# A change to a kernel

A Trainium2 kernel in raw Bass. Each change is traced through the code before it is run; then its result is given, and at the end why.

## The inputs

From the reference program:

~~~python
kernel_name = 'mk_conv_preact_d2_conv_nchw768_r2_e7c208'
~~~

The reference program's inputs, by name, type and shape:

~~~text
x: float32 [16, 384, 32, 32]
L0_conv_offset: float32 [48, 2]
~~~

## The kernel

This version passes the check below. Parts that the changes do not touch are left out, as marked.

~~~python
import numpy as np
import concourse.bass as bass
from concourse import mybir
from contextlib import ExitStack
FP32 = mybir.dt.float32
FP16 = mybir.dt.float16
INT32 = mybir.dt.int32
ALU = mybir.AluOpType
ACT = mybir.ActivationFunctionType
AX = mybir.AxisListType
BATCH, CHANNELS, HEIGHT, WIDTH = 16, 384, 32, 32
PIXELS = HEIGHT * WIDTH
OFFSETS = 48
BIND = CHANNELS // OFFSETS
PX_SCALE = 64.0
CT = CHANNELS // 128
GROUP = CHANNELS // 32
EPS = 1e-5
TARGET = 512
ROUND = 12582912.0
FAR = 31.5
HALF_SCALE = 256.0
RING = 12
EXTRA = BATCH - RING
DEEP = 3
EARLY = 2
FAST = 9
TAPS_X, TAPS_Y = WIDTH, 6
MORE_LINKS = 33
CHUNKS = 8
LATE_PATCH = {4: (0, 1), 5: (2,), 6: (3,), 7: (4, 5)}
SUM_PAIRS = [(a, b) for a in range(CT) for b in range(CT) if abs(a - b) <= 1]
CLUSTER = 8
CLUSTERS = OFFSETS // CLUSTER
SP_CLUSTERS, ACT_CLUSTERS = (0, 5, 2), (4, 1, 3)
BY_TILE = (0, BATCH - 2, BATCH - 1)
G_IOTA, G_DX, G_DY, G_NEAR = 0, 48, 83, 92
G_ROW = G_NEAR + 44
G_COL = G_ROW + CHUNKS
G_SPAN = G_COL + 1
G_INSIDE = G_SPAN + WIDTH + 2
G_EYE = G_INSIDE + WIDTH + 2
G_SUM = G_EYE + 128
G_HAD = G_SUM + 128 * len(SUM_PAIRS)
G_END = G_HAD + 128
SPLIT = (1, 2)
HELD = {1: 4, 2: 3}
PLUS, MINUS, PLUS_TWO, MINUS_TWO = range(4)
def geometry_constants():
    g = np.zeros((128, G_END), np.float32)
    p = np.arange(128)
    yi, xi = p // WIDTH, p % WIDTH
    g[:, G_IOTA:G_IOTA + OFFSETS] = np.arange(OFFSETS)
    g[:, G_DX:G_DX + 32] = xi[:, None] - np.arange(32)[None]
    g[:, G_DX + 32:G_DX + 35] = [-1, 0, 1]
    g[:, G_DY:G_DY + 6] = yi[:, None] - np.arange(6)[None] + 1
    g[:, G_DY + 6:G_DY + 9] = [-1, 0, 1]
    g[:, G_NEAR:G_NEAR + 44] = np.abs(g[:, G_DX:G_DX + 44]) <= 1
    g[:, G_ROW:G_ROW + CHUNKS] = 4 * np.arange(CHUNKS)[None] + yi[:, None]
    g[:, G_COL] = xi
    g[:, G_SPAN:G_INSIDE] = np.arange(-1, WIDTH + 1)
    g[:, G_INSIDE + 1:G_INSIDE + 1 + WIDTH] = 1
    g[:, G_EYE:G_EYE + 128] = np.eye(128)
    for n, (a, b) in enumerate(SUM_PAIRS):
        g[:, G_SUM + 128 * n:G_SUM + 128 * (n + 1)] = (128 * b + p[:, None]) // GROUP == (128 * a + p[None]) // GROUP
    g[:, G_HAD:G_HAD + 128] = hadamard()
    return g
def hadamard():
    h = np.array([[1.0]], np.float32)
    while h.shape[0] < 128:
        h = np.block([[h, h], [h, -h]])
    return h
def hadamard_constants():
    h = hadamard() / HALF_SCALE
    return np.concatenate([h, -h, 2 * h, -2 * h], axis=1).astype(np.float16)
def place_of(i):
    return (i - EXTRA) % RING
def blocks_in(u):
    return (FAST - u + DEEP - 1) // DEEP
def build(nc, x_pad, offset, geo, had, out):
    ds = bass.ds
    x1_rows = nc.dram_tensor("x1_rows", [CHANNELS, BATCH * PIXELS], FP32).ap()
    stat_rows = nc.dram_tensor("stat_rows", [CHANNELS, BATCH * 2], FP32).ap()
    gn_rows = nc.dram_tensor("gn_rows", [CHANNELS, BATCH * 2], FP32).ap()
    x_bcp = x_pad[:, PIXELS:PIXELS + CHANNELS * PIXELS].rearrange("b (t c n) -> b c t n", t=CT, c=128)
    out_v = out.rearrange("b (t c) h w -> b c t (h w)", t=CT)
    ctx = ExitStack()
    with ctx:
        def sb(name, shape, dt=FP32):
            return ctx.enter_context(nc.sbuf_tensor(name, shape, dt))
        def sem(name):
            return ctx.enter_context(nc.semaphore(name))
        ring = sb("ring", [128, CT, RING, PIXELS])
        blk = sb("blk", [128, 2 * DEEP, PIXELS])
        other_a = sb("other_a", [128, PIXELS])
        parts = sb("parts", [128, 6, 2, PIXELS], FP16)
        geo_sb = sb("geo_sb", [128, G_END])
# ... lines 98 to 101 left out
        rank = sb("rank", [128, OFFSETS])
        scrap = sb("scrap", [128, 4])
        count_f = sb("count_f", [128, 1])
        count_i = sb("count_i", [128, 1], INT32)
        sel = sb("sel", [128, FAST, 5])
        norm = sb("norm", [128, FAST, 2])
        view = sb("view", [128, FAST, CHUNKS + 1])
        place = sb("place", [128, FAST, 3], INT32)
        rows = sb("rows", [128, OFFSETS + CLUSTERS], INT32)
        halfstat = sb("halfstat", [128, 4, CT - 1, 2, 6])
        pivot = sb("pivot", [128, BATCH])
        sums = sb("sums", [128, 2, BATCH])
# ... lines 114 to 118 left out
        blk_half = sb("blk_half", [128, DEEP, 2, 6])
        blk_stat = sb("blk_stat", [128, DEEP, 2])
        early = parts[:, :, :, :].rearrange("p a b c -> p (a b c)").bitcast(FP32)
        wide = early[:, 0:OFFSETS * OFFSETS]
        flip = early[:, 0:2 * PIXELS].rearrange("p (u j c) -> p u j c", u=2, c=128)
        conv_w = early[:, OFFSETS * OFFSETS:OFFSETS * OFFSETS + FAST * TAPS_Y * TAPS_X]\
            .rearrange("p (k y x) -> p k y x", k=FAST, y=TAPS_Y)
        spare = OFFSETS * OFFSETS + FAST * TAPS_Y * TAPS_X
        px = early[:, spare:spare + 5 * OFFSETS].rearrange("p (v f) -> p v f", v=5)
        spare += 5 * OFFSETS
        wk = early[:, spare:spare + 6 * OFFSETS].rearrange("p (v f) -> p v f", v=6)
        spare += 6 * OFFSETS
# ... lines 131 to 141 left out
        ps = [ctx.enter_context(nc.psum_tensor(f"ps{n}", [128, 2, 512], FP32)) for n in range(4)]
        load_done = [sem(f"load_done{n}") for n in range(4)]
        const_in = sem("const_in")
# ... lines 145 to 147 left out
        rank_done = sem("rank_done")
# ... lines 149 to 169 left out
        blk_out = [sem(f"blk_out{u}") for u in range(DEEP)]
# ... lines 171 to 178 left out
        reload_done = sem("reload_done")
        patch_done = sem("patch_done")
        late_patch_done = sem("late_patch_done")
# ... lines 182 to 193 left out
        more_convolved = sem("more_convolved")
        more_ready = sem("more_ready")
        more_out = sem("more_out")
        more_patched = sem("more_patched")
        block = ctx.enter_context(nc.Block())
        def bc(ap, shape):
            return ap.broadcast_to(shape)
        def scaled(n, t):
            return blk[:, 2 * (t - 1) + n % 2, :]
        spare_parts = blk[:, 4, :].bitcast(FP16).rearrange("p (a n) -> p a n", a=2)
        def part_of(n, t, part):
            if t == 1:
                return parts[:, n % HELD[1], part, :]
            if n % HELD[2] == 2:
                return spare_parts[:, part, :]
            return parts[:, HELD[1] + n % HELD[2], part, :]
        def low(eng, n, t):
            eng.wait_ge(high_done[t], n + 1)
            eng.tensor_tensor(part_of(n, t, 1), scaled(n, t), part_of(n, t, 0), ALU.subtract).then_inc(low_done[t], 1)
        def patch(eng, clusters, first, count, signal, ready=None):
            def row_of(n):
                return eng.value_load(rows[0:1, n:n + 1], min_val=0, max_val=CHANNELS - BIND)
            def fetch(f, row):
                tile, part = BIND * f // 128, BIND * f % 128
                eng.dma_start(ring[part:part + BIND, tile, 0:count, :],
                              x1_rows[ds(row, BIND), first * PIXELS:(first + count) * PIXELS]
                              .rearrange("c (b n) -> c b n", n=PIXELS)).then_inc(signal, 16)
            at = {}
            if ready is not None and first:
                at = {n: row_of(n) for cluster in clusters for n in (OFFSETS + cluster, *range(CLUSTER * cluster, CLUSTER * (cluster + 1)))}
            for cluster in clusters:
                members = range(CLUSTER * cluster, CLUSTER * (cluster + 1))
                if ready is None:
                    for f in members:
                        fetch(f, row_of(f))
                else:
                    with eng.If((at[OFFSETS + cluster] if at else row_of(OFFSETS + cluster)) < FAST * BIND):
                        rows_of = [at[f] if at else row_of(f) for f in members]
                        for f, row in zip(members, rows_of):
                            with eng.If(row < FAST * BIND):
                                ready()
                                fetch(f, row)
        def fast_blocks_out(eng):
            for u in range(DEEP):
                eng.wait_ge(blk_out[u], 32 * blocks_in(u))
        def patch_kept(eng, clusters, active):
            with eng.If(active > FAST):
                eng.wait_ge(more_out, 32 * (OFFSETS - FAST))
                fast_blocks_out(eng)
                patch(eng, clusters, EXTRA, RING, more_patched)
                eng.wait_ge(more_patched, 16 * OFFSETS)
            patch(eng, clusters, EXTRA, RING, patch_done, lambda: fast_blocks_out(eng))
        def fetch_gn(eng, k):
            at = eng.value_load(place[0:1, k, 0:1], min_val=0, max_val=CHANNELS - BIND)
            eng.dma_start(blk_gn[:, k, :], gn_rows[ds(at, BIND), :].rearrange("c (b k) -> b c k", k=2)).then_inc(gn_in[k], 16)
        @block.sync
        def _(sp):
            sp.dma_start(off_sb[:, :], bc(offset.rearrange("(a f) k -> a (f k)", a=1), [128, 2 * OFFSETS])).then_inc(const_in, 16)
            sp.dma_start(geo_sb[:, :], geo).then_inc(const_in, 16)
            sp.dma_start(had_sb[:, :, :], had.rearrange("p (s n) -> p s n", s=4)).then_inc(const_in, 16)
            def fetch_shifted(k):
                at = sp.value_load(place[0:1, k, 2:3], min_val=1, max_val=PIXELS * (CHANNELS - BIND + 2) - 1)
                if k >= DEEP:
                    sp.wait_ge(flipped, k - DEEP + 1)
                sp.dma_start(blk[:, DEEP + k % DEEP, :],
                             x_pad[:, ds(at, BIND * PIXELS)].rearrange("b (c n) -> b c n", c=BIND)).then_inc(shift_in[k % DEEP], 16)
            def fetch_plain(k):
                at = sp.value_load(place[0:1, k, 1:2], min_val=PIXELS, max_val=PIXELS * (CHANNELS - BIND + 1))
                if k >= DEEP:
                    sp.wait_ge(blk_out[k % DEEP], 32 * (k // DEEP))
                sp.dma_start(blk[:, k % DEEP, :],
                             x_pad[:, ds(at, BIND * PIXELS)].rearrange("b (c n) -> b c n", c=BIND)).then_inc(x_in[k % DEEP], 16)
            for i in range(BATCH):
                if i >= 4:
                    sp.wait_ge(load_done[i % 4], 16 * (i // 4))
                if i >= RING:
                    sp.wait_ge(stat_done, i - RING + 1)
                    sp.wait_ge(sum_stat_done, i - RING + 1)
                sp.dma_start(ring[:, :, place_of(i), :], x_bcp[i]).then_inc(load_done[i % 4], 16)
                if i == RING - 1:
                    sp.wait_ge(place_done, 1)
# ... lines 275 to 280 left out
            sp.wait_ge(gn_done, 1)
            sp.dma_start(gn_rows.rearrange("(t c) n -> c t n", t=CT), gn[:, :, :, :].rearrange("c t b k -> c t (b k)")).then_inc(gn_out, 16)
            sp.wait_ge(gn_out, 16)
            for k in range(EARLY):
# ... lines 285 to 290 left out
            active = sp.value_load(count_i[0:1, 0:1], min_val=0, max_val=OFFSETS)
            with sp.If(active > FAST):
                for u in range(DEEP):
                    sp.wait_ge(blk_out[u], 32 * blocks_in(u))
                with sp.Fori(FAST, OFFSETS) as k:
                    m = k - FAST
                    sp.wait_ge(more_placed, 1)
# ... lines 298 to 300 left out
                    s_at = sp.value_load(place[0:1, 0, 2:3], min_val=1, max_val=PIXELS * (CHANNELS - BIND + 2) - 1)
                    sp.dma_start(blk[:, 0, :], x_pad[:, ds(x_at, BIND * PIXELS)].rearrange("b (c n) -> b c n", c=BIND)).then_inc(more_in, 16)
                    sp.dma_start(blk[:, DEEP, :], x_pad[:, ds(s_at, BIND * PIXELS)].rearrange("b (c n) -> b c n", c=BIND)).then_inc(more_in, 16)
                    sp.dma_start(blk_gn[:, 0, :], gn_rows[ds(c_at, BIND), :].rearrange("c (b k) -> b c k", k=2)).then_inc(more_in, 16)
                    sp.wait_ge(more_ready, m + 1)
                    sp.dma_start(x1_rows[ds(k * BIND, BIND), :].rearrange("c (b n) -> b c n", b=BATCH), blk[:, 0, :]).then_inc(more_out, 16)
                    sp.dma_start(stat_rows[ds(c_at, BIND), :].rearrange("c (b k) -> b c k", k=2), blk_stat[:, 0, :]).then_inc(more_out, 16)
            def stored(n):
                return 16 * sum(CT if i in BY_TILE else 1 for i in range(n % 2, n + 1, 2))
            def store(n):
                i = n + EXTRA
                if n >= 2:
                    sp.wait_ge(store_done[n % 2], stored(n - 2))
                if n in BY_TILE:
                    for t in (2, 0, 1):
                        sp.wait_ge(result_done[t], n + 1)
                        sp.dma_start(out_v[i % BATCH][:, t, :], ring[:, t, place_of(i), :]).then_inc(store_done[n % 2], 16)
                else:
                    for t in (2, 0, 1):
                        sp.wait_ge(result_done[t], n + 1)
                    sp.dma_start(out_v[i % BATCH], ring[:, :, place_of(i), :]).then_inc(store_done[n % 2], 16)
            def reload(j):
                sp.wait_ge(store_done[j % 2], stored(j))
                sp.dma_start(ring[:, :, j, :], x_bcp[j]).then_inc(reload_done, 16)
            patch_kept(sp, SP_CLUSTERS, active)
            for n in range(BATCH):
                if n in (1, EXTRA):
                    reload(n - 1)
                store(n)
                if 1 < n < EXTRA:
                    reload(n - 1)
                if n in LATE_PATCH:
                    if n == min(LATE_PATCH):
                        with sp.If(active > FAST):
                            sp.wait_ge(reload_done, 16 * EXTRA)
                            patch(sp, range(CLUSTERS), 0, EXTRA, more_patched)
                            sp.wait_ge(more_patched, 16 * 2 * OFFSETS)
                    patch(sp, LATE_PATCH[n], 0, EXTRA, late_patch_done, lambda: sp.wait_ge(reload_done, 16 * EXTRA))
            for n in range(BATCH - 2, BATCH):
                sp.wait_ge(store_done[n % 2], stored(n))
        @block.gpsimd
        def _(pool):
            def leave(k, u):
                c_at = pool.value_load(place[0:1, k, 0:1], min_val=0, max_val=CHANNELS - BIND)
                pool.wait_ge(x1_done, k + 1)
                pool.dma_start(x1_rows[BIND * k:BIND * (k + 1), :].rearrange("c (b n) -> b c n", b=BATCH), blk[:, u, :]).then_inc(blk_out[u], 16)
                pool.wait_ge(blk_stat_done, k + 1)
                pool.dma_start(stat_rows[ds(c_at, BIND), :].rearrange("c (b k) -> b c k", k=2), blk_stat[:, u, :]).then_inc(blk_out[u], 16)
            image = [128, HEIGHT, WIDTH]
            for k in range(EARLY):
                pool.wait_ge(slope_ready, k + 1)
                pool.tensor_tensor(aside[k].rearrange("p (y x) -> p y x", y=HEIGHT),
                                   bc(share[:, k, 1, :].rearrange("p (y o) -> p y o", o=1), image),
                                   bc(share[:, k, 0, :].rearrange("p (o x) -> p o x", o=1), image), ALU.mult).then_inc(mean_share, 1)
            pool.wait_ge(rank_done, 1)
            pool.wait_ge(place_done, 1)
            pool.wait_ge(stat_out, 16)
            for k in range(FAST):
                leave(k, k % DEEP)
            active = pool.value_load(count_i[0:1, 0:1], min_val=0, max_val=OFFSETS)
            fast_blocks_out(pool)
            with pool.If(active > FAST):
                pool.wait_ge(more_out, 32 * (OFFSETS - FAST))
            pool.dma_start(stat[:, :, :, :].rearrange("p t b k -> p t (b k)"),
                          stat_rows.rearrange("(t c) n -> c t n", t=CT)).then_inc(stat_patched, 16)
        @block.scalar
        def _(act):
            act.wait_ge(exp_in, 1)
            act.activation(taps[:, :, :], taps[:, :, :], ACT.Exp, scale=-2.0).then_inc(exp_done, 1)
            for i in range(BATCH):
# ... lines 371 to 380 left out
                if 0 <= k < EARLY:
                    act.wait_ge(conv_w_done, 1)
                    act.wait_ge(flipped, k + 1)
                    for j in range(CHUNKS):
                        last = act.activation(flip[:, k, j, :], ps[k][:, j // 4, 128 * (j % 4):128 * (j % 4 + 1)],
                                              ACT.Copy, scale=view[:, k, j:j + 1])
                    last.then_inc(flip_masked, 1)
            act.wait_ge(std_in, 1)
            act.activation(tmp[:, 1, :, :], tmp[:, 1, :, :], ACT.Sqrt).then_inc(std_done, 1)
            def centre(k, u):
                act.wait_ge(shift_in[u], 16 * (k // DEEP + 1))
                act.wait_ge(gn_in[k], 16)
                act.activation(blk[:, DEEP + u, :], blk[:, DEEP + u, :], ACT.Identity,
                               bias=blk_gn[:, k, 0:1], scale=1.0).then_inc(centred, 1)
            act.wait_ge(gn_done, 1)
            act.dma_start(stat_rows.rearrange("(t c) n -> c t n", t=CT), stat[:, :, :, :].rearrange("c t b k -> c t (b k)")).then_inc(stat_out, 16)
            act.wait_ge(gn_out, 16)
            for k in range(EARLY, DEEP + EARLY):
# ... lines 399 to 407 left out
                    act.wait_ge(more_in, 48 * m + 48)
                    act.activation(blk[:, DEEP, :], blk[:, DEEP, :], ACT.Identity,
                                   bias=blk_gn[:, 0, 0:1], scale=1.0).then_inc(more_centred, 1)
            patch_kept(act, ACT_CLUSTERS, active)
            act.wait_ge(std_in, 2)
            act.activation(tmp[:, 1, :, :], tmp[:, 1, :, :], ACT.Sqrt).then_inc(std_done, 1)
            act.wait_ge(gn_done, 2)
            def weigh_first(n):
                if n >= 2:
                    act.wait_ge(product_done[2], n - 1)
                act.activation(first_w[:, n % 2, :], geo_sb[:, G_HAD:G_HAD + 128], ACT.Copy,
                               scale=gn[:, 0, (n + EXTRA) % BATCH, 0:1]).then_inc(first_w_done, 1)
            def normalise(n, t):
                i = n + EXTRA
                if n >= 2:
                    act.wait_ge(low_done[t], n - 1)
                act.activation(scaled(n, t), ring[:, t, place_of(i), :], ACT.Identity,
                               bias=gn[:, t, i % BATCH, 1:2], scale=gn[:, t, i % BATCH, 0:1]).then_inc(xn_done[t], 1)
            def high(n, t):
                if n >= HELD[t]:
                    act.wait_ge(product_done[1 if t == 1 else 0], n - HELD[t] + 1)
                act.wait_ge(xn_done[t], n + 1)
                act.activation(part_of(n, t, 0), scaled(n, t), ACT.Copy).then_inc(high_done[t], 1)
            act.wait_ge(patch_done, 16 * FAST)
            for n in range(BATCH):
                if n == RING:
                    act.wait_ge(late_patch_done, 16 * FAST)
                weigh_first(n)
                for t in SPLIT:
                    normalise(n, t)
                for t in SPLIT:
                    high(n, t)
        @block.tensor
        def _(pe):
            pe.wait_ge(const_in, 48)
            def group_sums(count, bank, values):
                pe.wait_ge(sum_in, count)
                for n, (a, b) in enumerate(SUM_PAIRS):
                    rhs = values(b)
                    width = rhs.shape[-1]
                    last = pe.matmul(ps[0][:, bank, width * a:width * (a + 1)],
                                     geo_sb[:, G_SUM + 128 * n:G_SUM + 128 * (n + 1)], rhs,
                                     start=(n == 0), stop=(n == len(SUM_PAIRS) - 1))
                last.then_inc(sum_done, 1)
            eye = geo_sb[:, G_EYE:G_EYE + 128]
            def transpose_block(pixels, shifted):
                for j in range(CHUNKS):
                    last = pe.transpose(pixels[:, j // 4, 128 * (j % 4):128 * (j % 4 + 1)],
                                        shifted[:, 128 * j:128 * (j + 1)], eye)
                return last
# ... lines 458 to 470 left out
            def transposes(k):
                if k < EARLY:
                    pe.wait_ge(shift_in[k], 16)
                else:
                    pe.wait_ge(centred, k - EARLY + 1)
                if k >= 2:
                    pe.wait_ge(flip_masked, k - 1)
                transpose_block(ps[k % 2], blk[:, DEEP + k % DEEP, :]).then_inc(flipped, 1)
            def convolve(k):
                pe.wait_ge(flip_masked, k + 1)
                if 2 <= k < 2 + EARLY:
                    pe.wait_ge(partial_done, k - 1)
                elif k >= 2:
                    pe.wait_ge(x1_done, k - 1)
                convolve_block(ps[2 + k % 2], flip[:, k % 2], conv_w[:, k]).then_inc(convolved, 1)
# ... lines 486 to 494 left out
            for k in range(EARLY, FAST):
                if k + 1 < FAST:
                    transposes(k + 1)
                convolve(k)
            pe.wait_ge(rank_done, 1)
            active = pe.value_load(count_i[0:1, 0:1], min_val=0, max_val=OFFSETS)
            with pe.If(active > FAST):
                pe.wait_ge(x1_done, FAST)
                with pe.Fori(FAST, OFFSETS) as k:
                    m = k - FAST
                    pe.wait_ge(more_centred, m + 1)
                    transpose_block(ps[0], blk[:, DEEP, :]).then_inc(more_flipped, 1)
                    pe.wait_ge(more_masked, m + 1)
                    pe.wait_ge(more_conv_w, m + 1)
# ... lines 509 to 513 left out
            def split_product(n, t, sign, ends):
                for part in range(2):
                    for h in range(2):
                        last = pe.matmul(ps[n % 4][:, h, :], had_sb[:, sign, :], part_of(n, t, part)[:, 512 * h:512 * (h + 1)],
                                         start=False, stop=ends and part == 1, skip_group_check=True)
                return last
            def all_three(n):
                pe.wait_ge(first_w_done, n + 1)
                if n >= 4:
                    pe.wait_ge(result_done[1], n - 3)
                for h in range(2):
                    pe.matmul(ps[n % 4][:, h, :], first_w[:, n % 2, :], ring[:, 0, place_of(n + EXTRA), 512 * h:512 * (h + 1)],
                              start=True, stop=False, skip_group_check=True)
                pe.wait_ge(low_done[1], n + 1)
                split_product(n, 1, PLUS, False)
                pe.wait_ge(low_done[2], n + 1)
                split_product(n, 2, MINUS, True).then_inc(product_done[2], 1)
            def last_again(n):
                pe.wait_ge(result_done[2], n + 1)
                split_product(n, 2, PLUS_TWO, True).then_inc(product_done[0], 1)
            def middle_again(n):
                pe.wait_ge(result_done[0], n + 1)
                split_product(n, 1, MINUS_TWO, True).then_inc(product_done[1], 1)
# ... lines 537 to 544 left out
        def _(dve):
            links = [0]
            def link(ins):
                links[0] += 1
                ins.then_inc(dve_link, 1)
                dve.wait_ge(dve_link, links[0])
            dve.wait_ge(const_in, 48)
            iota = geo_sb[:, G_IOTA:G_IOTA + OFFSETS]
            off_v = off_sb[:, :].rearrange("p (f k) -> p k f", k=2)
            o, rnd = wk[:, 0:2, :], px[:, 1:3, :]
# ... lines 555 to 568 left out
            link(dve.tensor_tensor(wide_v, bc(wk[:, 1:2, :], full),
                                   bc(wk[:, 1, :].rearrange("p (f o) -> p f o", o=1), full), ALU.is_lt))
            link(dve.tensor_reduce(rank[:, :], wide_v, AX.X, ALU.add))
            link(dve.tensor_scalar(wk[:, 0, :], rank[:, :], float(BIND), None, ALU.mult))
            link(dve.tensor_reduce(wk[:, 1, 0:CLUSTERS], wk[:, 0, :].rearrange("p (a b) -> p a b", b=CLUSTER), AX.X, ALU.min))
            dve.tensor_copy(rows[:, 0:OFFSETS], wk[:, 0, :])
            dve.tensor_copy(rows[:, OFFSETS:], wk[:, 1, 0:CLUSTERS]).then_inc(rank_done, 1)
            def slot_parameters(slot_ids, n, link, placed, exp_in, exp_done, exp_count, weighed):
                keep = slice(0, n)
                shape = [128, n, OFFSETS]
                hit = wide[:, 0:n * OFFSETS].rearrange("p (k f) -> p k f", k=n)
                pick = wide[:, n * OFFSETS:2 * n * OFFSETS].rearrange("p (k f) -> p k f", k=n)
                rank_v = rank[:, :].rearrange("p (o f) -> p o f", o=1)
                link(dve.tensor_tensor(hit, bc(rank_v, shape), bc(slot_ids, shape), ALU.is_equal))
                for v in range(5):
                    link(dve.tensor_tensor(pick, hit, bc(px[:, v:v + 1, :], shape), ALU.mult))
                    link(dve.tensor_reduce(sel[:, keep, v], pick, AX.X, ALU.add))
                f, dx, dy = sel[:, keep, 0:1], sel[:, keep, 1:2], sel[:, keep, 2:3]
                link(dve.tensor_scalar(place_f[:, keep, 0:1], f, float(BIND), None, ALU.mult))
                link(dve.tensor_scalar(place_f[:, keep, 1:2], f, float(BIND * PIXELS), float(PIXELS), ALU.mult, ALU.add))
                link(dve.scalar_tensor_tensor(place_f[:, keep, 2:3], dy, -float(WIDTH), dx, ALU.mult, ALU.subtract))
                link(dve.tensor_scalar(place_f[:, keep, 2:3], place_f[:, keep, 2:3], 1.0 - PIXELS, PIXELS - 1.0, ALU.max, ALU.min))
                link(dve.tensor_tensor(place_f[:, keep, 2:3], place_f[:, keep, 2:3], place_f[:, keep, 1:2], ALU.add))
                dve.tensor_copy(place[:, keep, :], place_f[:, keep, :]).then_inc(placed, 1)
                link(dve.tensor_tensor(taps[:, keep, 0:35], bc(geo_sb[:, G_DX:G_DX + 35].rearrange("p (o d) -> p o d", o=1), [128, n, 35]),
                                       bc(sel[:, keep, 3:4], [128, n, 35]), ALU.add))
                link(dve.tensor_tensor(taps[:, keep, 35:44], bc(geo_sb[:, G_DY:G_DY + 9].rearrange("p (o d) -> p o d", o=1), [128, n, 9]),
                                       bc(sel[:, keep, 4:5], [128, n, 9]), ALU.add))
                dve.tensor_tensor(taps[:, keep, :], taps[:, keep, :], taps[:, keep, :], ALU.mult).then_inc(exp_in, 1)
                link(dve.tensor_tensor(view[:, keep, 0:CHUNKS], bc(geo_sb[:, G_ROW:G_ROW + CHUNKS].rearrange("p (o d) -> p o d", o=1), [128, n, CHUNKS]),
                                       bc(dy, [128, n, CHUNKS]), ALU.subtract))
                link(dve.tensor_tensor(view[:, keep, CHUNKS:], bc(geo_sb[:, G_COL:G_COL + 1].rearrange("p (o d) -> p o d", o=1), [128, n, 1]),
                                       dx, ALU.subtract))
                link(dve.tensor_scalar(view[:, keep, :], view[:, keep, :], 15.5, None, ALU.subtract))
                link(dve.tensor_tensor(view[:, keep, :], view[:, keep, :], view[:, keep, :], ALU.mult))
                link(dve.tensor_scalar(view[:, keep, :], view[:, keep, :], 256.0, None, ALU.is_lt))
                link(dve.tensor_tensor(view[:, keep, 0:CHUNKS], view[:, keep, 0:CHUNKS], bc(view[:, keep, CHUNKS:], [128, n, CHUNKS]), ALU.mult))
                dve.wait_ge(exp_done, exp_count)
                link(dve.tensor_tensor(taps[:, keep, :], taps[:, keep, :],
                                       bc(geo_sb[:, G_NEAR:G_NEAR + 44].rearrange("p (o d) -> p o d", o=1), [128, n, 44]), ALU.mult))
                link(dve.tensor_reduce(norm[:, keep, 0:1], taps[:, keep, 32:35], AX.X, ALU.add))
                link(dve.tensor_reduce(norm[:, keep, 1:2], taps[:, keep, 41:44], AX.X, ALU.add))
                link(dve.reciprocal(norm[:, keep, :], norm[:, keep, :]))
                link(dve.tensor_tensor(taps[:, keep, 0:32], taps[:, keep, 0:32], bc(norm[:, keep, 0:1], [128, n, 32]), ALU.mult))
                link(dve.tensor_tensor(taps[:, keep, 35:41], taps[:, keep, 35:41], bc(norm[:, keep, 1:2], [128, n, 6]), ALU.mult))
                link(dve.tensor_tensor(conv_w[:, keep, :, :],
                                       bc(taps[:, keep, 35:41].rearrange("p k (y o) -> p k y o", o=1), [128, n, 6, 32]),
                                       bc(taps[:, keep, 0:32].rearrange("p k (o x) -> p k o x", o=1), [128, n, 6, 32]), ALU.mult))
                dve.tensor_copy(norm[:, keep, :], norm[:, keep, :]).then_inc(weighed, 1)
            def slot_ids(k, n):
                return geo_sb[:, ds(G_IOTA + k, n)].rearrange("p (k o) -> p k o", o=1)
            slot_parameters(slot_ids(0, FAST), FAST, link, place_done, exp_in, exp_done, 1, conv_w_done)
            def combine(i):
                dve.wait_ge(stat_done, i + 1)
                for t in range(CT - 1):
                    last = dve.bn_aggr(stat[:, t, i, :], halfstat[:, i % 4, t, :, :].rearrange("p h s -> p (h s)"))
                return last
            for i in range(BATCH):
                dve.wait_ge(load_done[i % 4], 16 * (i // 4 + 1))
                for t in range(CT - 1):
                    for h in range(2):
                        last = dve.bn_stats(halfstat[:, i % 4, t, h, :], ring[:, t, place_of(i), 512 * h:512 * (h + 1)])
                last.then_inc(stat_done, 1)
                if i >= 1:
                    combine(i - 1)
# ... lines 634 to 640 left out
            def early_shares():
                keep, shape = slice(0, EARLY), [128, EARLY, 2, WIDTH]
                wide_shape = [128, EARLY, 2, WIDTH + 2]
                def const(at):
                    return bc(geo_sb[:, at:at + WIDTH + 2].rearrange("p (k a c) -> p k a c", k=1, a=1), wide_shape)
                link(dve.tensor_tensor(in_view, const(G_SPAN), bc(sel[:, keep, 1:3].rearrange("p k (a o) -> p k a o", o=1), wide_shape), ALU.subtract))
# ... lines 647 to 659 left out
            def centre_moments():
                link(dve.tensor_tensor(first_moment, mean, group_mean, ALU.subtract))
                link(dve.tensor_tensor(second_moment, first_moment, first_moment, ALU.mult))
                dve.tensor_tensor(second_moment, second_moment, var, ALU.add).then_inc(sum_in, 1)
            dve.memset(scrap[:, 0:1], 0.0).then_inc(sum_in, 1)
            early_shares()
# ... lines 666 to 669 left out
            dve.wait_ge(sum_done, 2)
            dve.tensor_scalar(variance, by_tile[1], 1.0 / GROUP, EPS, ALU.mult, ALU.add).then_inc(std_in, 1)
            dve.tensor_scalar(gn[:, :, :, 0], group_mean, -1.0, None, ALU.mult)
            dve.wait_ge(std_done, 1)
            link(dve.reciprocal(gn[:, :, :, 1], variance))
            dve.memset(scrap[:, 1:2], 0.0).then_inc(gn_done, 1)
            def mask_pixels(pixels, shifted, k):
                return dve.tensor_tensor(pixels, shifted[:, :, :].rearrange("p a (j c) -> p (a j) c", c=128),
                                         bc(view[:, k, 0:CHUNKS].rearrange("p (j o) -> p j o", o=1), [128, CHUNKS, 128]), ALU.mult)
            def add_displaced(x1, sums, rstd):
                return dve.scalar_tensor_tensor(x1, sums[:, :, :].rearrange("p a n -> p (a n)"), rstd, x1, ALU.mult, ALU.add)
            def mask_block(k):
                dve.wait_ge(flipped, k + 1)
                if k >= 2:
                    dve.wait_ge(convolved, k - 1)
                mask_pixels(flip[:, k % 2], ps[k % 2], k).then_inc(flip_masked, 1)
            def partial(k):
                u = k % DEEP
                dve.wait_ge(convolved, k + 1)
                dve.wait_ge(x_in[u], 16 * (k // DEEP + 1))
                return add_displaced(blk[:, u, :], ps[2 + k % 2], blk_gn[:, k, 1:2])
            def finish(k):
                u = k % DEEP
                dve.wait_ge(x1_done, k + 1)
                for h in range(2):
                    last = dve.bn_stats(blk_half[:, u, h, :], blk[:, u, 512 * h:512 * (h + 1)])
                link(last)
                dve.bn_aggr(blk_stat[:, u, :], blk_half[:, u, :, :].rearrange("p h s -> p (h s)")).then_inc(blk_stat_done, 1)
# ... lines 698 to 703 left out
            for k in range(EARLY):
                dve.wait_ge(mean_share, k + 1)
                dve.wait_ge(partial_done, k + 1)
                dve.tensor_tensor(blk[:, k, :], blk[:, k, :], aside[k], ALU.add).then_inc(x1_done, 1)
                finish(k)
                if k == 0:
# ... lines 710 to 716 left out
            with dve.If(active > FAST):
                dve.wait_ge(convolved, FAST)
                for u in range(DEEP):
                    dve.wait_ge(blk_out[u], 32 * blocks_in(u))
                with dve.Fori(FAST, OFFSETS) as k:
                    m = k - FAST
                    step = [0]
                    def more(ins):
                        step[0] += 1
                        ins.then_inc(more_link, 1)
                        dve.wait_ge(more_link, MORE_LINKS * m + step[0])
# ... lines 728 to 734 left out
                    more(last)
                    dve.memset(scrap[:, 2:3], 0.0)
                    dve.bn_aggr(blk_stat[:, 0, :], blk_half[:, 0, :, :].rearrange("p h s -> p (h s)")).then_inc(more_ready, 1)
                    dve.wait_ge(more_out, 32 * m + 32)
                    dve.memset(scrap[:, 3:4], 0.0)
                    assert step[0] == MORE_LINKS, step[0]
            dve.wait_ge(stat_patched, 16)
# ... lines 742 to 758 left out
            def result(n, m):
                i = n + EXTRA
                dve.wait_ge(product_done[m], n + 1)
                dve.scalar_tensor_tensor(ring[:, m, place_of(i), :], ps[n % 4][:, :, :].rearrange("p a n -> p (a n)"),
                                         beta[:, i % BATCH:i % BATCH + 1], ring[:, m, place_of(i), :],
                                         ALU.add, ALU.add).then_inc(result_done[m], 1)
            for t in SPLIT:
                low(dve, 0, t)
# ... lines 767 to 777 left out
def kernel(x, L0_conv_offset):
# ... lines 779 to 786 left out
    args = [nc.dram_tensor(name, a.shape, mybir.dt.from_np(a.dtype), kind="ExternalInput").ap() for name, a in arrays.items()]
    out = nc.dram_tensor("out", (BATCH, CHANNELS, HEIGHT, WIDTH), FP32, kind="ExternalOutput").ap()
# ... lines 789 to 792 left out
~~~

## The check

Each version is built for the chip and then run in the instruction-level simulator with its race detector on. The run must end, and the outputs must be finite and agree with the reference within bounds. A version can fail by a data race, a semaphore race, a deadlock, NaN or inf, wrong values, a read of memory that it has not written, or a refusal by the build. The simulator fills memory that was never written with NaN and refuses most reads of bytes that still belong to an earlier tile.

## Change 1, to the kernel above

~~~diff
--- before.py
+++ after.py
@@ -28,11 +28,7 @@
 TAPS_X, TAPS_Y = WIDTH, 6
 MORE_LINKS = 33
 CHUNKS = 8
-LATE_PATCH = {4: (0, 1), 5: (2,), 6: (3,), 7: (4, 5)}
 SUM_PAIRS = [(a, b) for a in range(CT) for b in range(CT) if abs(a - b) <= 1]
-CLUSTER = 8
-CLUSTERS = OFFSETS // CLUSTER
-SP_CLUSTERS, ACT_CLUSTERS = (0, 5, 2), (4, 1, 3)
 BY_TILE = (0, BATCH - 2, BATCH - 1)
 G_IOTA, G_DX, G_DY, G_NEAR = 0, 48, 83, 92
 G_ROW = G_NEAR + 44
@@ -42,12 +38,14 @@
 G_EYE = G_INSIDE + WIDTH + 2
 G_SUM = G_EYE + 128
 G_HAD = G_SUM + 128 * len(SUM_PAIRS)
-G_END = G_HAD + 128
+G_LANE = G_HAD + 128
+G_END = G_LANE + 1
+G_OWN, G_ALL = G_END, G_END + CT * OFFSETS
 SPLIT = (1, 2)
 HELD = {1: 4, 2: 3}
 PLUS, MINUS, PLUS_TWO, MINUS_TWO = range(4)
 def geometry_constants():
-    g = np.zeros((128, G_END), np.float32)
+    g = np.zeros((128, G_ALL), np.float32)
     p = np.arange(128)
     yi, xi = p // WIDTH, p % WIDTH
     g[:, G_IOTA:G_IOTA + OFFSETS] = np.arange(OFFSETS)
@@ -64,6 +62,9 @@
     for n, (a, b) in enumerate(SUM_PAIRS):
         g[:, G_SUM + 128 * n:G_SUM + 128 * (n + 1)] = (128 * b + p[:, None]) // GROUP == (128 * a + p[None]) // GROUP
     g[:, G_HAD:G_HAD + 128] = hadamard()
+    own = (128 * np.arange(CT)[None, :, None] + p[:, None, None]) // BIND == np.arange(OFFSETS)[None, None]
+    g[:, G_OWN:G_OWN + CT * OFFSETS] = own.reshape(128, -1)
+    g[:, G_LANE] = p % BIND
     return g
 def hadamard():
     h = np.array([[1.0]], np.float32)
@@ -79,7 +80,8 @@
     return (FAST - u + DEEP - 1) // DEEP
 def build(nc, x_pad, offset, geo, had, out):
     ds = bass.ds
-    x1_rows = nc.dram_tensor("x1_rows", [CHANNELS, BATCH * PIXELS], FP32).ap()
+    x1_kept = nc.dram_tensor("x1_kept", [CHANNELS, RING * PIXELS], FP32).ap()
+    x1_late = nc.dram_tensor("x1_late", [CHANNELS, EXTRA * PIXELS], FP32).ap()
     stat_rows = nc.dram_tensor("stat_rows", [CHANNELS, BATCH * 2], FP32).ap()
     gn_rows = nc.dram_tensor("gn_rows", [CHANNELS, BATCH * 2], FP32).ap()
     x_bcp = x_pad[:, PIXELS:PIXELS + CHANNELS * PIXELS].rearrange("b (t c n) -> b c t n", t=CT, c=128)
@@ -107,7 +109,8 @@
         norm = sb("norm", [128, FAST, 2])
         view = sb("view", [128, FAST, CHUNKS + 1])
         place = sb("place", [128, FAST, 3], INT32)
-        rows = sb("rows", [128, OFFSETS + CLUSTERS], INT32)
+        row_f = sb("row_f", [128, 2, CT])
+        row_at = sb("row_at", [128, CT], INT32)
         halfstat = sb("halfstat", [128, 4, CT - 1, 2, 6])
         pivot = sb("pivot", [128, BATCH])
         sums = sb("sums", [128, 2, BATCH])
@@ -124,6 +127,7 @@
         conv_w = early[:, OFFSETS * OFFSETS:OFFSETS * OFFSETS + FAST * TAPS_Y * TAPS_X]\
             .rearrange("p (k y x) -> p k y x", k=FAST, y=TAPS_Y)
         spare = OFFSETS * OFFSETS + FAST * TAPS_Y * TAPS_X
+        own = early[:, OFFSETS * OFFSETS:OFFSETS * OFFSETS + CT * OFFSETS]
         px = early[:, spare:spare + 5 * OFFSETS].rearrange("p (v f) -> p v f", v=5)
         spare += 5 * OFFSETS
         wk = early[:, spare:spare + 6 * OFFSETS].rearrange("p (v f) -> p v f", v=6)
@@ -210,46 +214,26 @@
         def low(eng, n, t):
             eng.wait_ge(high_done[t], n + 1)
             eng.tensor_tensor(part_of(n, t, 1), scaled(n, t), part_of(n, t, 0), ALU.subtract).then_inc(low_done[t], 1)
-        def patch(eng, clusters, first, count, signal, ready=None):
-            def row_of(n):
-                return eng.value_load(rows[0:1, n:n + 1], min_val=0, max_val=CHANNELS - BIND)
-            def fetch(f, row):
-                tile, part = BIND * f // 128, BIND * f % 128
-                eng.dma_start(ring[part:part + BIND, tile, 0:count, :],
-                              x1_rows[ds(row, BIND), first * PIXELS:(first + count) * PIXELS]
-                              .rearrange("c (b n) -> c b n", n=PIXELS)).then_inc(signal, 16)
-            at = {}
-            if ready is not None and first:
-                at = {n: row_of(n) for cluster in clusters for n in (OFFSETS + cluster, *range(CLUSTER * cluster, CLUSTER * (cluster + 1)))}
-            for cluster in clusters:
-                members = range(CLUSTER * cluster, CLUSTER * (cluster + 1))
-                if ready is None:
-                    for f in members:
-                        fetch(f, row_of(f))
-                else:
-                    with eng.If((at[OFFSETS + cluster] if at else row_of(OFFSETS + cluster)) < FAST * BIND):
-                        rows_of = [at[f] if at else row_of(f) for f in members]
-                        for f, row in zip(members, rows_of):
-                            with eng.If(row < FAST * BIND):
-                                ready()
-                                fetch(f, row)
         def fast_blocks_out(eng):
             for u in range(DEEP):
-                eng.wait_ge(blk_out[u], 32 * blocks_in(u))
-        def patch_kept(eng, clusters, active):
-            with eng.If(active > FAST):
-                eng.wait_ge(more_out, 32 * (OFFSETS - FAST))
-                fast_blocks_out(eng)
-                patch(eng, clusters, EXTRA, RING, more_patched)
-                eng.wait_ge(more_patched, 16 * OFFSETS)
-            patch(eng, clusters, EXTRA, RING, patch_done, lambda: fast_blocks_out(eng))
+                eng.wait_ge(blk_out[u], 48 * blocks_in(u))
+        def rows_out(eng, row, count, tile, sem):
+            for rows, first, last in ((x1_late, 0, EXTRA), (x1_kept, EXTRA, BATCH)):
+                eng.dma_start(rows[row, :].rearrange("c (b n) -> b c n", n=PIXELS),
+                              tile[BIND * first:BIND * last, :]).then_inc(sem, 16)
+        def gather_rows(eng, rows, limit, first, count, signal):
+            for t in range(CT):
+                eng.indirect_dma_start(ring[:, t, first:first + count, :].rearrange("p b n -> p (b n)"), None,
+                                       rows[0:limit, :], bass.IndirectOffsetOnAxis(ap=row_at[:, t:t + 1], axis=0),
+                                       bounds_check=limit - 1, oob_is_err=False).then_inc(signal, 16)
         def fetch_gn(eng, k):
             at = eng.value_load(place[0:1, k, 0:1], min_val=0, max_val=CHANNELS - BIND)
             eng.dma_start(blk_gn[:, k, :], gn_rows[ds(at, BIND), :].rearrange("c (b k) -> b c k", k=2)).then_inc(gn_in[k], 16)
         @block.sync
         def _(sp):
             sp.dma_start(off_sb[:, :], bc(offset.rearrange("(a f) k -> a (f k)", a=1), [128, 2 * OFFSETS])).then_inc(const_in, 16)
-            sp.dma_start(geo_sb[:, :], geo).then_inc(const_in, 16)
+            sp.dma_start(geo_sb[:, :], geo[:, 0:G_END]).then_inc(const_in, 16)
+            sp.dma_start(own, geo[:, G_OWN:G_ALL]).then_inc(const_in, 16)
             sp.dma_start(had_sb[:, :, :], had.rearrange("p (s n) -> p s n", s=4)).then_inc(const_in, 16)
             def fetch_shifted(k):
                 at = sp.value_load(place[0:1, k, 2:3], min_val=1, max_val=PIXELS * (CHANNELS - BIND + 2) - 1)
@@ -260,7 +244,7 @@
             def fetch_plain(k):
                 at = sp.value_load(place[0:1, k, 1:2], min_val=PIXELS, max_val=PIXELS * (CHANNELS - BIND + 1))
                 if k >= DEEP:
-                    sp.wait_ge(blk_out[k % DEEP], 32 * (k // DEEP))
+                    sp.wait_ge(blk_out[k % DEEP], 48 * (k // DEEP))
                 sp.dma_start(blk[:, k % DEEP, :],
                              x_pad[:, ds(at, BIND * PIXELS)].rearrange("b (c n) -> b c n", c=BIND)).then_inc(x_in[k % DEEP], 16)
             for i in range(BATCH):
@@ -291,7 +275,7 @@
             active = sp.value_load(count_i[0:1, 0:1], min_val=0, max_val=OFFSETS)
             with sp.If(active > FAST):
                 for u in range(DEEP):
-                    sp.wait_ge(blk_out[u], 32 * blocks_in(u))
+                    sp.wait_ge(blk_out[u], 48 * blocks_in(u))
                 with sp.Fori(FAST, OFFSETS) as k:
                     m = k - FAST
                     sp.wait_ge(more_placed, 1)
@@ -303,7 +287,7 @@
                     sp.dma_start(blk[:, DEEP, :], x_pad[:, ds(s_at, BIND * PIXELS)].rearrange("b (c n) -> b c n", c=BIND)).then_inc(more_in, 16)
                     sp.dma_start(blk_gn[:, 0, :], gn_rows[ds(c_at, BIND), :].rearrange("c (b k) -> b c k", k=2)).then_inc(more_in, 16)
                     sp.wait_ge(more_ready, m + 1)
-                    sp.dma_start(x1_rows[ds(k * BIND, BIND), :].rearrange("c (b n) -> b c n", b=BATCH), blk[:, 0, :]).then_inc(more_out, 16)
+                    rows_out(sp, ds(k * BIND, BIND), BIND, blk[:, 0, :], more_out)
                     sp.dma_start(stat_rows[ds(c_at, BIND), :].rearrange("c (b k) -> b c k", k=2), blk_stat[:, 0, :]).then_inc(more_out, 16)
             def stored(n):
                 return 16 * sum(CT if i in BY_TILE else 1 for i in range(n % 2, n + 1, 2))
@@ -322,20 +306,12 @@
             def reload(j):
                 sp.wait_ge(store_done[j % 2], stored(j))
                 sp.dma_start(ring[:, :, j, :], x_bcp[j]).then_inc(reload_done, 16)
-            patch_kept(sp, SP_CLUSTERS, active)
             for n in range(BATCH):
                 if n in (1, EXTRA):
                     reload(n - 1)
                 store(n)
                 if 1 < n < EXTRA:
                     reload(n - 1)
-                if n in LATE_PATCH:
-                    if n == min(LATE_PATCH):
-                        with sp.If(active > FAST):
-                            sp.wait_ge(reload_done, 16 * EXTRA)
-                            patch(sp, range(CLUSTERS), 0, EXTRA, more_patched)
-                            sp.wait_ge(more_patched, 16 * 2 * OFFSETS)
-                    patch(sp, LATE_PATCH[n], 0, EXTRA, late_patch_done, lambda: sp.wait_ge(reload_done, 16 * EXTRA))
             for n in range(BATCH - 2, BATCH):
                 sp.wait_ge(store_done[n % 2], stored(n))
         @block.gpsimd
@@ -343,7 +319,7 @@
             def leave(k, u):
                 c_at = pool.value_load(place[0:1, k, 0:1], min_val=0, max_val=CHANNELS - BIND)
                 pool.wait_ge(x1_done, k + 1)
-                pool.dma_start(x1_rows[BIND * k:BIND * (k + 1), :].rearrange("c (b n) -> b c n", b=BATCH), blk[:, u, :]).then_inc(blk_out[u], 16)
+                rows_out(pool, slice(BIND * k, BIND * (k + 1)), BIND, blk[:, u, :], blk_out[u])
                 pool.wait_ge(blk_stat_done, k + 1)
                 pool.dma_start(stat_rows[ds(c_at, BIND), :].rearrange("c (b k) -> b c k", k=2), blk_stat[:, u, :]).then_inc(blk_out[u], 16)
             image = [128, HEIGHT, WIDTH]
@@ -360,9 +336,18 @@
             active = pool.value_load(count_i[0:1, 0:1], min_val=0, max_val=OFFSETS)
             fast_blocks_out(pool)
             with pool.If(active > FAST):
-                pool.wait_ge(more_out, 32 * (OFFSETS - FAST))
+                pool.wait_ge(more_out, 48 * (OFFSETS - FAST))
             pool.dma_start(stat[:, :, :, :].rearrange("p t b k -> p t (b k)"),
                           stat_rows.rearrange("(t c) n -> c t n", t=CT)).then_inc(stat_patched, 16)
+            with pool.If(active > FAST):
+                gather_rows(pool, x1_kept, CHANNELS, 0, RING, more_patched)
+                pool.wait_ge(more_patched, 16 * CT)
+            gather_rows(pool, x1_kept, FAST * BIND, 0, RING, patch_done)
+            pool.wait_ge(reload_done, 16 * EXTRA)
+            with pool.If(active > FAST):
+                gather_rows(pool, x1_late, CHANNELS, 0, EXTRA, more_patched)
+                pool.wait_ge(more_patched, 16 * 2 * CT)
+            gather_rows(pool, x1_late, FAST * BIND, 0, EXTRA, late_patch_done)
         @block.scalar
         def _(act):
             act.wait_ge(exp_in, 1)
@@ -408,7 +393,6 @@
                     act.wait_ge(more_in, 48 * m + 48)
                     act.activation(blk[:, DEEP, :], blk[:, DEEP, :], ACT.Identity,
                                    bias=blk_gn[:, 0, 0:1], scale=1.0).then_inc(more_centred, 1)
-            patch_kept(act, ACT_CLUSTERS, active)
             act.wait_ge(std_in, 2)
             act.activation(tmp[:, 1, :, :], tmp[:, 1, :, :], ACT.Sqrt).then_inc(std_done, 1)
             act.wait_ge(gn_done, 2)
@@ -428,10 +412,10 @@
                     act.wait_ge(product_done[1 if t == 1 else 0], n - HELD[t] + 1)
                 act.wait_ge(xn_done[t], n + 1)
                 act.activation(part_of(n, t, 0), scaled(n, t), ACT.Copy).then_inc(high_done[t], 1)
-            act.wait_ge(patch_done, 16 * FAST)
+            act.wait_ge(patch_done, 16 * CT)
             for n in range(BATCH):
                 if n == RING:
-                    act.wait_ge(late_patch_done, 16 * FAST)
+                    act.wait_ge(late_patch_done, 16 * CT)
                 weigh_first(n)
                 for t in SPLIT:
                     normalise(n, t)
@@ -439,7 +423,7 @@
                     high(n, t)
         @block.tensor
         def _(pe):
-            pe.wait_ge(const_in, 48)
+            pe.wait_ge(const_in, 64)
             def group_sums(count, bank, values):
                 pe.wait_ge(sum_in, count)
                 for n, (a, b) in enumerate(SUM_PAIRS):
@@ -548,7 +532,7 @@
                 links[0] += 1
                 ins.then_inc(dve_link, 1)
                 dve.wait_ge(dve_link, links[0])
-            dve.wait_ge(const_in, 48)
+            dve.wait_ge(const_in, 64)
             iota = geo_sb[:, G_IOTA:G_IOTA + OFFSETS]
             off_v = off_sb[:, :].rearrange("p (f k) -> p k f", k=2)
             o, rnd = wk[:, 0:2, :], px[:, 1:3, :]
@@ -569,10 +553,12 @@
             link(dve.tensor_tensor(wide_v, bc(wk[:, 1:2, :], full),
                                    bc(wk[:, 1, :].rearrange("p (f o) -> p f o", o=1), full), ALU.is_lt))
             link(dve.tensor_reduce(rank[:, :], wide_v, AX.X, ALU.add))
-            link(dve.tensor_scalar(wk[:, 0, :], rank[:, :], float(BIND), None, ALU.mult))
-            link(dve.tensor_reduce(wk[:, 1, 0:CLUSTERS], wk[:, 0, :].rearrange("p (a b) -> p a b", b=CLUSTER), AX.X, ALU.min))
-            dve.tensor_copy(rows[:, 0:OFFSETS], wk[:, 0, :])
-            dve.tensor_copy(rows[:, OFFSETS:], wk[:, 1, 0:CLUSTERS]).then_inc(rank_done, 1)
+            own_v = own.rearrange("p (t f) -> p t f", t=CT)
+            own_rank = wide[:, 0:CT * OFFSETS].rearrange("p (t f) -> p t f", t=CT)
+            link(dve.tensor_tensor(own_rank, own_v, bc(rank[:, :].rearrange("p (o f) -> p o f", o=1), [128, CT, OFFSETS]), ALU.mult))
+            link(dve.tensor_reduce(row_f[:, 0, :], own_rank, AX.X, ALU.add))
+            link(dve.tensor_scalar(row_f[:, 1, :], row_f[:, 0, :], float(BIND), None, ALU.mult))
+            dve.tensor_scalar(row_at[:, :], row_f[:, 1, :], geo_sb[:, G_LANE:G_LANE + 1], None, ALU.add).then_inc(rank_done, 1)
             def slot_parameters(slot_ids, n, link, placed, exp_in, exp_done, exp_count, weighed):
                 keep = slice(0, n)
                 shape = [128, n, OFFSETS]
@@ -717,7 +703,7 @@
             with dve.If(active > FAST):
                 dve.wait_ge(convolved, FAST)
                 for u in range(DEEP):
-                    dve.wait_ge(blk_out[u], 32 * blocks_in(u))
+                    dve.wait_ge(blk_out[u], 48 * blocks_in(u))
                 with dve.Fori(FAST, OFFSETS) as k:
                     m = k - FAST
                     step = [0]
@@ -735,7 +721,7 @@
                     more(last)
                     dve.memset(scrap[:, 2:3], 0.0)
                     dve.bn_aggr(blk_stat[:, 0, :], blk_half[:, 0, :, :].rearrange("p h s -> p (h s)")).then_inc(more_ready, 1)
-                    dve.wait_ge(more_out, 32 * m + 32)
+                    dve.wait_ge(more_out, 48 * m + 48)
                     dve.memset(scrap[:, 3:4], 0.0)
                     assert step[0] == MORE_LINKS, step[0]
             dve.wait_ge(stat_patched, 16)
~~~

### Trace

1. The diff in order.
 - Constants: `LATE_PATCH` and the clusters go. `G_LANE`, `G_OWN` and `G_ALL` come, and `geo` widens by 1 + 144 columns.
 - DRAM: `x1_rows` is split into `x1_kept` [384, 12·1024] and `x1_late` [384, 4·1024].
 - SBUF: `rows` gives way to `row_f` [128,2,3] and `row_at` [128,3] INT32. `own` is a view of `early` at 2304..2448.
 - Helpers: `patch` and `patch_kept` go. `rows_out` makes two DMAs and `gather_rows` makes three indirect DMAs. `blk_out` counts go from 32 to 48 per block.
 - SP: one more constant DMA (`const_in` 64), `more_out` 48 per trip, patch calls removed.
 - Pool: `leave` uses `rows_out`. Gathers follow `stat_patched`.
 - ACT: `patch_kept` removed, and the waits become `16 * CT`.
 - PE and DVE: `const_in` 64, `row_at` computed, `blk_out` and `more_out` counts updated.

2. Constants and geometry. `G_LANE` is `G_HAD + 128`, the last column of `geo_sb`, whose width is `G_END`. The DMA takes `geo[:, 0:G_END]`, so the shapes agree. `G_OWN:G_ALL` is 3·48 = 144 columns, equal to `own`. The array is built with `G_ALL` columns, and `kernel` makes the DRAM tensor from `a.shape`; its other lines are left out. SBUF falls: `rows` had 54 ints per partition, the two new tensors have 9 words, and `geo_sb` gains one.

3. Does `own` share bytes with something written too early? It lies at 2304..2448, inside `conv_w` (2304..4032). `wide_v` ends at 48·48 = 2304, and `px` begins at 4032. DVE waits for 64 on `const_in`, which counts four DMAs. `own` is read by the `own_rank` product, and that instruction is linked. `conv_w` is written much later, in `slot_parameters`. `own_rank` occupies `wide[0:144]`, after the linked reduce into `rank` has consumed `wide_v`. `hit` overwrites it only after the linked reduce into `row_f[:, 0]`. The overlap is ordered.

4. `row_at` values. Channel c = 128t+p has f = c//8. For t=0, p=0 only f=0 is set, giving rank[0]·8+0. For t=1, p=13, c=141, f=17, lane 13%8 = 5 and 141%8 = 5. For t=2, p=127, c=383, f=47, lane 7. This is the old `rank * BIND` start plus the row within the block. `row_f[:,1]` is linked before the last `tensor_scalar`, whose [P,1] scalar is fp32 and whose INT32 output goes to SBUF. `rank_done` sits on that last instruction, and pool waits for it before any gather.

5. `rows_out` layout. `blk` is loaded from `b c n`, so partition = 8b + c. Late takes partitions 0:32, images 0..3; the destination view is [4,8,1024]. Kept takes 32:128, images 4..15; the view is [12,8,1024]. Both sides have equal element counts, and together they cover the 128 partitions. The argument `count` is unused, which harms nothing.

6. Counts on `blk_out`. A block now increments 16+16+16 = 48. With FAST=9 and DEEP=3 `blocks_in(u)` is 3, so the final value is 144. `fetch_plain(3)` waits for 48 and `fetch_plain(6)` for 96. Could another block's increments satisfy an early wait? Block k+3 on the same u is issued only after `x1_done` k+4, which needs that plain fetch. No. `more_out` is 48 per trip; DVE waits `48 * m + 48` and pool 48·39, both the full total. SP trip m+1 stores only after `more_ready` m+2, which DVE gives after the wait for trip m, so no increments of different trips mix.

7. Kept gather slots. `place_of(4)` = 0 and `place_of(15)` = 11, so slot j holds image j+4, which is column block j of `x1_kept`. The destination for each t is 12288 consecutive floats per partition, and a source row is 12288 floats. Does an index above the bound damage unselected channels? `bounds_check` is 71 with `oob_is_err=False`; ranks 0..8 give rows 0..71, which are fetched. The rest are skipped and keep x. Rows 0..71 of `x1_kept` were all written by nine `leave` calls, and `fast_blocks_out(pool)` precedes the gather. The Trainium skill (DMA: Bandwidth & Descriptors) says a dependent DMA needs the first one's full completion count; that wait is present. The destination partitions come through dim 0.

8. Who still uses the ring when the kept gather writes it? Statistics readers on DVE and ACT finish before `gn_done`; pool waited for `stat_out`, which ACT issues after `gn_done`. The loads of slots 8..11 completed before those statistics. The group sums feeding `gn_done` depend on them. Ordered.

9. Removed waits. ACT lost `fast_blocks_out`, yet `scaled` writes `blk` slots 0..3, the source of the block stores. ACT waits `patch_done` at 48; those three gathers are issued by pool after all `blk_out` totals, and after the `more_out` total in the active branch. So the chain remains. SP lost its own waits too, but its stores wait for `result_done`, downstream of that chain. DVE's `low` follows `high_done`. No reuse of `parts` comes earlier than ACT's `high`.

10. Late gather. Slots 0..3 are stored for n=0..3, then reloaded; `reload(j)` waits `stored(j)`. Pool waits `reload_done` 64, all four reloads, then writes slots 0..3 from `x1_late`. Could the reads of n=0..3 by PE or ACT still run? `result_done` for all three tiles precedes each reload, and each result follows its products. `place_of(16)` is 0, so n=12 reads image 0 from slot 0. ACT waits `late_patch_done` 48 before n=12. PE's direct read of tile 0 follows `first_w_done`, also after that wait.

11. Is there a cycle? Pool waits for reloads, which need results 0..3, which need `patch_done`, issued earlier on pool. SP no longer waits for a patch. ACT meets the late wait only at n=12, while reload 3 needs n=3. Stat readback and DVE's `stat_patched` come before pool's gathers. Progress is free.

12. Active branch. The full gather with limit 384 completes (`more_patched` 48) before the limited one. The late one waits for 96 = 16·2·3, the sum of both rounds. Writes to the same slots are therefore serialized, and every row was written by FAST plus 39 loop trips.

13. Left-out DVE lines (around `early_shares`, and after `stat_patched`) cannot be tested for stale names or counts. Nothing printed depends on one.

14. Weighing. The riskiest access is the bounded indirect write into `ring`. It is closed by `fast_blocks_out(pool)` before it and `act.wait_ge(patch_done, 16 * CT)` after it; the late one by `pool.wait_ge(reload_done, 16 * EXTRA)`. No step leads to a failure. What remains is how the builder treats the skipped rows and the wide indirect rows. The forecast is a pass.

Verdict before the run: it passes the check (chance of passing: 82 in 100).

### Result

The version passed the check. It also gave the right result on a Trainium2 chip.

## Why change 1 passed

A near version was refused by the build:

~~~text
AssertionError: ran out of SBUF while allocating tensor blk_half (dt.float32[128, 3, 2, 6]); need 144B, have 56B (base=229288, top=229344)
  line 771, in kernel: build(nc, *args, out)
  line 124, in build: blk_half = sb("blk_half", [128, DEEP, 2, 6])
  line 93, in sb: return ctx.enter_context(nc.sbuf_tensor(name, shape, dt))
~~~

From that version to this one (the hunks that bear on the fault; 7 others are left out):

~~~diff
--- before.py
+++ after.py
@@ -40,12 +39,12 @@
 G_SUM = G_EYE + 128
 G_HAD = G_SUM + 128 * len(SUM_PAIRS)
-G_OWN = G_HAD + 128
-G_LANE = G_OWN + CT * OFFSETS
+G_LANE = G_HAD + 128
 G_END = G_LANE + 1
+G_OWN, G_ALL = G_END, G_END + CT * OFFSETS
 SPLIT = (1, 2)
 HELD = {1: 4, 2: 3}
 PLUS, MINUS, PLUS_TWO, MINUS_TWO = range(4)
 def geometry_constants():
-    g = np.zeros((128, G_END), np.float32)
+    g = np.zeros((128, G_ALL), np.float32)
     p = np.arange(128)
     yi, xi = p // WIDTH, p % WIDTH
@@ -113,5 +112,4 @@
         row_f = sb("row_f", [128, 2, CT])
         row_at = sb("row_at", [128, CT], INT32)
-        limit = sb("limit", [128, 1])
         halfstat = sb("halfstat", [128, 4, CT - 1, 2, 6])
         pivot = sb("pivot", [128, BATCH])
@@ -130,4 +128,5 @@
             .rearrange("p (k y x) -> p k y x", k=FAST, y=TAPS_Y)
         spare = OFFSETS * OFFSETS + FAST * TAPS_Y * TAPS_X
+        own = early[:, OFFSETS * OFFSETS:OFFSETS * OFFSETS + CT * OFFSETS]
         px = early[:, spare:spare + 5 * OFFSETS].rearrange("p (v f) -> p v f", v=5)
         spare += 5 * OFFSETS
@@ -233,5 +233,6 @@
         def _(sp):
             sp.dma_start(off_sb[:, :], bc(offset.rearrange("(a f) k -> a (f k)", a=1), [128, 2 * OFFSETS])).then_inc(const_in, 16)
-            sp.dma_start(geo_sb[:, :], geo).then_inc(const_in, 16)
+            sp.dma_start(geo_sb[:, :], geo[:, 0:G_END]).then_inc(const_in, 16)
+            sp.dma_start(own, geo[:, G_OWN:G_ALL]).then_inc(const_in, 16)
             sp.dma_start(had_sb[:, :, :], had.rearrange("p (s n) -> p s n", s=4)).then_inc(const_in, 16)
             def fetch_shifted(k):
~~~

The place that could most easily have broken is SBUF space. The owner table, `CT * OFFSETS` = 144 fp32 columns, takes 576 B per partition.

The near version kept it inside `geo_sb`: `G_LANE = G_OWN + CT * OFFSETS` put `G_END` past the table. It also had `limit`. The message says `blk_half` needed 144 B with 56 B left, 88 B short.

In this version `G_LANE = G_HAD + 128`, with `G_END = G_LANE + 1` unchanged, leaves the table out of `geo_sb`. It is loaded by `sp.dma_start(own, geo[:, G_OWN:G_ALL])` into `early`, bytes that `parts` already owns. Removing 576 B and the 4 B of `limit` covers the 88 B and the 24 B of `blk_stat`. That sum uses the printed shapes only.

The overlay holds because `own` (2304..2448) lies in `conv_w` (2304..4032), outside `wide_v` (0..2304) and `px`, which starts at 4032. `dve.wait_ge(const_in, 64)` covers all four loads. The linked `own_rank` product reads `own` before `slot_parameters` writes `conv_w`. The code gives this ordering; the message gives the space rule.

The gathers are held by `fast_blocks_out(pool)` and the `patch_done`, `reload_done` and `late_patch_done` waits.

The trace in hindsight. The forecast was right. Step 2 settled the space by direction: 54 words leave; 9 plus 1 arrive, 176 B less. Step 3 settled the overlay.

One step has a false detail. Step 9 says "`blk` slots 0..3, the source of the block stores", but the stores read `blk[:, u, :]` with u in 0..2, and slot 3 is `DEEP + 0`, a shifted block. The chain it draws still stands.

Steps 6, 7, 10 and 12 recount correctly: 144, 48·39 = 1872, rows 0..71, slot 0 at n = 12, and 48 then 96.

Step 7 assumed skipped rows "keep x"; step 14 kept that as a doubt, and the passes in the simulator and on the chip settle it for the inputs checked. Step 13 rested on left-out lines.

To carry over. When a change adds a constant table to a kernel near its SBUF limit, sum the bytes per partition. If the table overlays a scratch view, check its column range and that its last read precedes the next writer of those columns.
